# A change to a kernel

A Trainium2 kernel in raw Bass. Each change is traced through the code before it is run; then its result is given, and at the end why.

## The inputs

From the reference program:

~~~python
kernel_name = 'mk_adaln_d1_jaxref_r8_24d72a'
~~~

The reference program's inputs, by name, type and shape:

~~~text
L0_attn_x: float32 [8, 512, 128]
L0_attn_Wqkv: float32 [128, 384]
L0_attn_bqkv: float32 [384]
L0_attn_Wout: float32 [128, 128]
L0_attn_bout: float32 [128]
L0_attn_omega: float32 [2, 16, 8, 32]
L0_attn_quad_nodes: float32 [2]
L0_attn_quad_weights: float32 [2]
L0_ffn_positions: int32 [128]
L0_ffn_theta: float32 [32]
L0_ffn_gamma1: float32 [128]
L0_ffn_gamma2: float32 [128]
L0_ffn_q_w: float32 [128, 1024]
L0_ffn_q_b: float32 [1024]
L0_ffn_k_w: float32 [128, 1024]
L0_ffn_k_b: float32 [1024]
L0_ffn_v_w: float32 [128, 1024]
L0_ffn_v_b: float32 [1024]
L0_ffn_o_w: float32 [1024, 128]
L0_ffn_o_b: float32 [128]
L0_ffn_router_w: float32 [128, 31]
L0_ffn_router_b: float32 [31]
L0_ffn_sh_w1: float32 [128, 128]
L0_ffn_sh_b1: float32 [128]
L0_ffn_sh_w2: float32 [128, 128]
L0_ffn_sh_b2: float32 [128]
L0_ffn_re_w1: float32 [31, 128, 128]
L0_ffn_re_b1: float32 [31, 128]
L0_ffn_re_w2: float32 [31, 128, 128]
L0_ffn_re_b2: float32 [31, 128]
L0_c: float32 [8, 128]
L0_wmod: float32 [128, 768]
~~~

## The kernel

This version passes the check below. Parts that the changes do not touch are left out, as marked.

~~~python
from contextlib import ExitStack
from itertools import count as count_from
import numpy as np
import concourse.bass as bass
from concourse import mybir
F32 = mybir.dt.float32
BF16 = mybir.dt.bfloat16
U32 = mybir.dt.uint32
I32 = mybir.dt.int32
F32R = mybir.dt.float32r
ALU = mybir.AluOpType
ACT = mybir.ActivationFunctionType
# ... lines 13 to 31 left out
SETS = NB * HALF
AUNITS = SETS * TB
# ... lines 34 to 61 left out
def build_block(nc, a, out):
    ctx = ExitStack()
    with ctx:
# ... lines 65 to 68 left out
        bank = [ctx.enter_context(nc.psum_tensor(f"bank{i}", [P, 512], F32)) for i in range(5)]
        pt_banks = ctx.enter_context(nc.psum_tensor("pt_banks", [P, 2, 512], F32))
        bank += [pt_banks[:, 0], pt_banks[:, 1], ctx.enter_context(nc.psum_tensor("bank7", [P, 512], F32))]
# ... lines 72 to 260 left out
        def norm_at(n, first):
            b, r = divmod(n - first, HALF * TB)
            return b if r == 0 and 0 <= b < NB and n < AUNITS else None
        def norm_left(first):
            return [b for b in range(NB) if b * HALF * TB + first >= AUNITS]
# ... lines 266 to 407 left out
        def _(pool):
# ... lines 409 to 447 left out
            for n in range(AUNITS):
# ... lines 449 to 454 left out
                if norm_at(n, N_BIAS) is not None:
# ... lines 456 to 489 left out
            def add_an(b, an=None):
                pool.wait_ge(an_ready, b + 1)
                ab = ao_all[:, b * TB:(b + 1) * TB, :]
                nc.gpsimd.tensor_tensor(ab, ab, t_rows[:, b % 2, :, 0:D] if an is None else an, ALU.add).then_inc(ao_plus, 1)
            x_low(0)
            for u in range(UNITS):
# ... lines 496 to 501 left out
                for k in range(TOPK):
                    if batch_at(u - 1, T_SEND + k) is not None:
                        send(batch_at(u - 1, T_SEND + k), k)
                if batch_at(u - 1, T_TURN) is not None:
# ... lines 506 to 534 left out
        def _(act):
# ... lines 536 to 547 left out
            nc.scalar.activation(root2s, root2s, ACT.Sqrt).then_inc(su_sin, 1)
            act.wait_ge(su_pool, 3)
            act.wait_ge(ln_var, 1)
            nc.scalar.activation(std[:], mv[:, :, 1], ACT.Sqrt, bias=eps_col).then_inc(ln_std, 1)
            def save_h(g):
                act.wait_ge(hT_done, g + 1)
                nc.scalar.activation(h_t, bank[0][:], ACT.Copy).then_inc(hT_ready, 1)
            def save_qkv(g):
                for t in range(TB):
                    act.wait_ge(qkv_done, g * TB + (t + 1))
                    m = nc.scalar.activation(qkv[:, t, :], bank[1 + t][:, 0:3 * D], ACT.Copy)
                m.then_inc(qkv_ready, 1)
                act.wait_ge(qkv_ready, g + 1)
                nc.scalar.activation(sq, qkv[:, :, 0:2 * D], ACT.Square).then_inc(sq_ready, 1)
            def norms(g):
                act.wait_ge(ss_ready, g + 1)
                nc.scalar.activation(ss, ss, ACT.Sqrt).then_inc(nrm_ready, 1)
            def save_qk(g):
                for n, slab in enumerate((slab_q, slab_k)):
                    act.wait_ge(qknT_done, g * 2 + (n + 1))
                    nc.scalar.activation(slab[:, bass.ds(g * SEQ, SEQ)], bank[5 + n][:], ACT.Copy).then_inc(qknT_saved, 1)
            save_h(0)
            save_qkv(0)
            with act.Fori(0, NB - 1) as g:
                save_h(g + 1)
                norms(g)
                act.wait_ge(qkn_ready, g + 1)
                act.wait_ge(v_saved, g + 1)
                save_qkv(g + 1)
                save_qk(g)
            norms(NB - 1)
            save_qk(NB - 1)
            def deviation(b):
                act.wait_ge(a3_var, b + 1)
                if b:
                    act.wait_ge(h2_ready, b)
                nc.scalar.activation(std[:, 0:TB], mv[:, 0:TB, 1], ACT.Sqrt, bias=eps_col).then_inc(a3_std, 1)
            def norm_squares(b):
                act.wait_ge(h2_ready, b + 1)
                if b == 0:
                    act.wait_ge(x_clear, 80)
                if b >= 2:
                    act.wait_ge(xn_ready, b - 1)
                for t in range(TB):
                    at = b % 2 * TB + t
                    m = nc.scalar.activation(slab_x[:, (b * TB + t) * P:(b * TB + t + 1) * P], ao_all[:, b * TB + t, :], ACT.Square,
                                             accum_out=ms[:, at:at + 1])
                m.then_inc(a3_ms, 1)
            def rms_root(b):
                act.wait_ge(a3_ms, b + 1)
                m = ms[:, b % 2 * TB:(b % 2 + 1) * TB]
                nc.scalar.activation(m, m, ACT.Sqrt, bias=eps_col, scale=1.0 / D).then_inc(a3_rms, 1)
            def save_xn(b, turned):
                act.wait_ge(xnT_done, b + 1)
                nc.scalar.activation(slab_x[:, b * SEQ:(b + 1) * SEQ], turned[:], ACT.Copy).then_inc(xnT_saved, 1)
            def feature_exp(f, c):
                s, is_q = divmod(f, 2)
                act.wait_ge(min_done, f * HP + c + 1)
                e = (kf, qf)[is_q][:, s % HALF, c]
                nc.scalar.activation(e, e, ACT.Exp, bias=neg_s).then_inc(exp_done, 1)
            def save_kT(n):
                if unit_of(n)[3] == TB - 1:
                    return
                act.wait_ge(kT_done, states(n))
                nc.scalar.activation(kf_tok[:, n % 2].rearrange("p a b -> p (a b)"), bank[4][:],
                                     ACT.Copy).then_inc(kT_ready, 1)
            def save_o(n):
                act.wait_ge(oT_done, n + 1)
                if n:
                    act.wait_ge(o2_done, n)
                nc.scalar.activation(o_t, o_bank, ACT.Copy).then_inc(oT_ready, 1)
            def save_att(b):
                act.wait_ge(attT_done, b + 1)
                nc.scalar.activation(att_t[b], bank[4][:], ACT.Copy).then_inc(attT_ready, 1)
            act.wait_ge(su_dve, SU_STEPS)
            act.wait_ge(su_sin, 3)
            act.wait_ge(v_saved, NB)
            for f, c in early_clips:
                feature_exp(f, c)
            save_kT(0)
# ... lines 628 to 647 stand in the diff
                    if norm_at(n, N_ROOT):
                        rms_root(norm_at(n, N_ROOT) - 1)
                if norm_at(n, N_SQUARE) is not None:
                    norm_squares(norm_at(n, N_SQUARE))
            act.wait_ge(ld_wqkv, 16)
            nc.scalar.activation(w_src[:, :, 0, :], w_src[:, :, 0, :], ACT.Copy, scale=-0.125).then_inc(w_split, 1)
            save_att(NB - 1)
            act.wait_ge(x1_done, NB)
            act.wait_ge(w_split, 1)
            nc.scalar.activation(w_hl[:, 0].bitcast(F32R), w_src, ACT.Copy).then_inc(w_split, 1)
            deviation(NB - 1)
            rms_root(NB - 2)
            norm_squares(NB - 1)
            rms_root(NB - 1)
            save_xn(NB - 2, bank[0])
            save_xn(NB - 1, bank[1])
            def x_high(b):
                if b >= 2:
                    act.wait_ge(k_done, (b - 1) * PAIR)
                    act.wait_ge(v_done, (b - 1) * PAIR)
                nc.scalar.activation(x_hl[:, b % 2, 0].bitcast(F32R), slab_x[:, b * SEQ:(b + 1) * SEQ], ACT.Copy).then_inc(x_hi, 1)
            def exp_p(u, t, heads=(0, 1)):
                if t == 0 and u >= 2:
                    act.wait_ge(p_inv, u - 1)
                for h in heads:
                    act.wait_ge(s_min, 8 * u + 2 * t + h + 1)
                    pr = prob[t][:, h, :]
                    nc.scalar.activation(pr, pr, ACT.Exp, bias=low[:, t, h:h + 1], scale=-1.0,
                                         accum_out=rsum[:, u % 2, t, h:h + 1]).then_inc(p_exp, 1)
            def save_pt(u, t):
                act.wait_ge(pT_done, 8 * u + 2 * t + 2)
                nc.scalar.activation(pt[:, :, 0:t + 1, t * P:(t + 1) * P],
                                     pt_banks[:, :, 0:(t + 1) * P].rearrange("p h (k q) -> p h k q", q=P),
                                     ACT.Copy).then_inc(pT_ready, 1)
            def save_raw(n, u):
                if u:
                    act.wait_ge((q_part, k_part)[n], u)
                act.wait_ge((q_done, k_done)[n], u + 1)
                nc.scalar.activation(raw[:, 2 * n, :], bank[n][:], ACT.Identity,
                                     bias=bias_qkv[:, u % PAIR, n:n + 1]).then_inc((q_saved, k_saved)[n], 1)
            def t_square(b, t, squared):
                if t == 0:
                    act.wait_ge(o_added, (b + 1) * PAIR)
                    if b:
                        act.wait_ge(an_ready, b)
                    if 2 <= b < NB - 1:
                        act.wait_ge(sent[b % 2], SENT * (b // 2))
                        act.wait_ge(anT_done, b - 1)
                        act.wait_ge(ao_plus, b - 1)
                nc.scalar.activation(squared[:, t], ao_all[:, b * TB + t, :], ACT.Square, accum_out=t_ms[:, t:t + 1]).then_inc(t_msd, 1)
            def t_root(b):
                act.wait_ge(t_msd, (b + 1) * TB)
                nc.scalar.activation(t_ms[:], t_ms[:], ACT.Sqrt, bias=eps_col, scale=1.0 / D).then_inc(t_rms, 1)
            def square_in(u, t):
                b = batch_at(u, T_SQUARE)
                if b is not None:
                    t_square(b, t, t_rows[:, b % 2, :, 0:D])
            def save_an(b):
                act.wait_ge(x_lo, b + 1)
                act.wait_ge(anT_done, b + 1)
                nc.scalar.activation(an_t[:, b, :], bank[int(b == NB - 1)][:], ACT.Copy).then_inc(anT_ready, 1)
            def gate_exp(b):
                act.wait_ge(lg_ready, b + 1)
                nc.scalar.activation(logit, logit, ACT.Exp).then_inc(ex_ready, 1)
            phase_end(act, a_done)
            act.wait_ge(a_done, 5)
            x_high(0)
            for u in range(2):
                save_raw(0, u)
                save_raw(1, u)
            for u in range(UNITS):
                if u:
                    save_pt(u - 1, 2)
                exp_p(u, 0)
                if u + 2 < UNITS:
                    save_raw(0, u + 2)
                if u:
                    save_pt(u - 1, 3)
                exp_p(u, 1)
                square_in(u, 0)
# ... lines 728 to 737 left out
                if batch_at(u, T_SQUARE) is not None:
# ... lines 739 to 741 left out
                if batch_at(u, T_TURN) is not None:
                    save_an(batch_at(u, T_TURN))
                if batch_at(u, T_EXP) is not None:
# ... lines 745 to 797 left out
        def _(pe):
# ... lines 799 to 844 left out
            def turn_k(n):
# ... lines 846 to 849 left out
                if n:
                    pe.wait_ge(kT_ready, states(n - 1))
                    if turned_in(n - 1) is not None:
                        pe.wait_ge(attT_ready, turned_in(n - 1) + 1)
                if n > 1:
                    pe.wait_ge(st_ready, states(n - 2))
                    if turned_in(n - 2) is not None:
# ... lines 857 to 861 left out
                s, _, j, t = unit_of(n)
                if t == 0:
                    pe.wait_ge(kf_ready, s * HP + HP)
                    pe.wait_ge(qw_ready, s * HP + HP)
                if n:
                    pe.wait_ge(aw_ready, 2 * n)
                for c in range(HP):
                    for par in range(2):
                        rs = slice(64 * par, 64 * par + 64)
                        m = mm(bank[5 + par][:, c * P:(c + 1) * P], kf[rs, j, c, t * P:(t + 1) * P], qf[rs, j, c, t * P:(t + 1) * P])
                        if c == HP - 1:
                            m.then_inc(aw_done, 1)
            def values(n):
                s, b, j, t = unit_of(n)
                if n:
                    pe.wait_ge(att_ready, n)
                if t:
                    pe.wait_ge(st_ready, states(n - 1))
                    for slot in range(2):
                        for g in range(4):
                            c, par = divmod(slot * 4 + g, 2)
                            rs = slice(64 * par, 64 * par + 64)
                            mm(o_bank[32 * g:32 * g + 32, slot * P:(slot + 1) * P], state[rs, c, :],
                               qf[rs, j, c, t * P:(t + 1) * P], start=slot == 0, stop=False, skip_group_check=True)
                pe.wait_ge(v_set, b * TB + t + 1)
                pe.wait_ge(aw_ready, 2 * n + 2)
                for slot in range(2):
                    for g in range(4):
                        c, par = divmod(slot * 4 + g, 2)
                        m = mm(o_bank[32 * g:32 * g + 32, slot * P:(slot + 1) * P], v_one[:, t, 4 * c + 2 * j + par, :],
                               att_w[:, n % 2, par, c, :], start=t == 0 and slot == 0, stop=slot == 1, skip_group_check=True)
                m.then_inc(oT_done, 1)
            def new_state(n):
                s, b, j, t = unit_of(n)
                if t == TB - 1:
                    return
                pe.wait_ge(kT_ready, states(min(n + 1, AUNITS - 1)))
                if norm_at(n, N_TURN) is not None:
                    pe.wait_ge(xnT_saved, norm_at(n, N_TURN) + 1)
                if n:
                    pe.wait_ge(st_ready, states(n - 1))
                for c in range(HP):
                    for par in range(2):
                        m = mm(st_new[64 * par:64 * par + 64, c * 9:(c + 1) * 9], kf_tok[:, n % 2, c, 64 * par:64 * par + 64],
                               v_one[:, t, 4 * c + 2 * j + par, 0:9])
                m.then_inc(st_done, 1)
            def turn_o(n):
                pe.wait_ge(oT_ready, n + 1)
                for slot in range(2):
                    m = nc.tensor.transpose(o_bank[:, slot * P:(slot + 1) * P], o_t[:, slot * P:(slot + 1) * P], ident)
                m.then_inc(o2_done, 1)
            def turn_att(b):
                pe.wait_ge(att_ready, (b + 1) * HALF * TB)
                pe.wait_ge(kT_ready, states(min((b + 1) * HALF * TB, AUNITS - 1)))
                pe.wait_ge(st_ready, states((b + 1) * HALF * TB - 1))
                for t in range(TB):
                    m = nc.tensor.transpose(bank[4][:, t * P:(t + 1) * P], att[:, t], ident)
                m.then_inc(attT_done, 1)
            def project(b):
                pe.wait_ge(attT_ready, b + 1)
                pe.wait_ge(st_ready, states(min((b + 1) * HALF * TB, AUNITS - 1)))
                for t in range(TB):
                    m = mm(bank[4][:, t * P:(t + 1) * P], att_t[b][:, t * P:(t + 1) * P], wa_out[:])
                m.then_inc(wo_done, 1)
            def turn_xn(b, to):
                pe.wait_ge(xn_ready, b + 1)
                for t in range(TB):
                    m = nc.tensor.transpose(to[:, t * P:(t + 1) * P], ao_all[:, b * TB + t, :], ident)
                m.then_inc(xnT_done, 1)
            pe.wait_ge(ld_wb, 48)
            for p in range(PAIR):
                m = mm(bank[7][:, 3 * P:4 * P], bias_qkv[:, p, 2:3].to_broadcast([P, P]), wo[:, p, :], start=p == 0, stop=p == PAIR - 1)
            m.then_inc(ob_done, 1)
            pe.wait_ge(qknT_saved, 2 * NB)
            for f in range(3):
                features(f)
            products(0)
            turn_k(0)
            for n in range(AUNITS):
                s, b, j, t = unit_of(n)
# ... lines 942 to 953 stand in the diff
                    pe.wait_ge(kT_ready, states(n))
                    pe.wait_ge(st_ready, states(n - 1))
# ... lines 956 to 964 stand in the diff
            turn_xn(NB - 1, bank[1])
            def project_qk(n, u):
                b, p = divmod(u, PAIR)
                pe.wait_ge(x_lo, b + 1)
                if u:
                    pe.wait_ge((q_saved, k_saved)[n], u)
                if n == 0 and batch_at(u - 3, T_TURN) is not None:
                    pe.wait_ge(anT_ready, batch_at(u - 3, T_TURN) + 1)
                if n == 0 and batch_at(u - 3, T_LOGIT) is not None:
                    pe.wait_ge(lg_read, batch_at(u - 3, T_LOGIT) + 1)
                if n == 0 and batch_at(u - 3, T_RANK) is not None:
                    pe.wait_ge(rank_read, batch_at(u - 3, T_RANK) * 2 + 2)
                if n == 1 and u >= 8:
                    pe.wait_ge(o_added, u - 7)
                for k, (wp, xp) in enumerate(((0, 0), (1, 0), (0, 1))):
                    m = mm(bank[n][:], w_hl[:, wp, p, n, :].bitcast(F32R), x_hl[:, b % 2, xp, :].bitcast(F32R),
                           start=k == 0, stop=k == 2)
                m.then_inc((q_done, k_done)[n], 1)
            def project_v(c):
                half, t = divmod(c, TB)
                b, at = half // 2, half % 2 * TB
                pe.wait_ge(x_lo, b + 1)
                to = bank[(2, 5, 6, 7)[c] if c < TB else 2]
                if c >= TB:
                    pe.wait_ge(v_ready, c)
                if c >= TB:
                    pe.wait_ge(inv_saved, c - TB + 1)
                for k, (xp, wp) in enumerate(((0, 0), (0, 1), (1, 0))):
                    m = mm(to[:], x_hl[:, b % 2, xp, t * P:(t + 1) * P].bitcast(F32R),
                           w_hl[:, wp, at:at + TB, 2, :].bitcast(F32R), start=k == 0, stop=k == 2)
                m.then_inc(v_done, 1)
            def scores(u, t):
                par = u % 2
                heads = [(slice(64 * h, 64 * h + 64), bank[3 + h][:, score_cols(t)]) for h in range(2)]
                if t != 1 and (u or t):
                    pe.wait_ge(s_min, 8 * u + 2 * t)
                if t == 0:
                    pe.wait_ge(q_ready, u + 1)
                    pe.wait_ge(k_ready, u + 1)
                    for rs, out in heads:
                        mm(out, q_rot[rs, par, 0:P], k_rot[rs, par, 0:P]).then_inc(s_done, 1)
                    return
                pe.wait_ge(qk_lo, u * 2 + 2)
                for n, (qp, kp) in enumerate(((0, 0), (0, 1), (1, 0))):
                    for rs, out in heads:
                        m = mm(out, q_hl[rs, par, qp, t * P:(t + 1) * P].bitcast(F32R),
                               k_hl[rs, par, kp, 0:(t + 1) * P].bitcast(F32R), start=n == 0, stop=n == 2)
                        if n == 2:
                            m.then_inc(s_done, 1)
            def turn(u, t):
                if u or t:
                    pe.wait_ge(pT_ready, 4 * u + t)
                else:
                    pe.wait_ge(v_ready, TB)
                for h in range(2):
                    pe.wait_ge(p_exp, 8 * u + 2 * t + h + 1)
                    for k in range(t + 1):
                        m = nc.tensor.transpose(bank[5 + h][:, k * P:(k + 1) * P],
                                                prob[t][:, h, k * P:(k + 1) * P], ident)
                    m.then_inc(pT_done, 1)
            def turn_inverse(u):
                pe.wait_ge(p_inv, u + 1)
                pe.wait_ge(v_ready, min(u + TB, UNITS))
                nc.tensor.transpose(bank[2][0:2 * TB, 0:P], rinv[:, u % 2].rearrange("p t h -> p (t h)"), ident).then_inc(inv_done, 1)
            def context(u):
                par = u // TB % 2
                pe.wait_ge(v_ready, u // TB * TB + TB)
                pe.wait_ge(pT_ready, 4 * u + 4)
                if u:
                    pe.wait_ge(c_ready, u)
                for k in range(TB):
                    for h in range(2):
                        at = (u % TB * 2 + h) * 64
                        m = mm(bank[7][64 * h:64 * h + 64, k * P:SEQ], v_sb[:, par, k, at:at + 64],
                               pt[:, h, k, k * P:SEQ], start=k == 0, stop=k == TB - 1)
                m.then_inc(c_done, 1)
            def output(o, to=bank[1]):
                g, t = divmod(o, TB)
                pe.wait_ge(c_ready, g * TB + TB)
                pe.wait_ge(k_saved, min(o + 8, UNITS))
# ... lines 1045 to 1050 left out
            def turn_an(b, to, an=None):
# ... lines 1052 to 1054 left out
                for t in range(TB):
                    m = nc.tensor.transpose(to[:, t * P:(t + 1) * P], t_rows[:, b % 2, t, 0:D] if an is None else an[:, t], ident)
# ... lines 1057 to 1073 left out
            def routing(u):
                for first, work_on in ((T_TURN, turn_an), (T_LOGIT, logits), (T_RANK, ranks)):
                    b = batch_at(u, first)
                    if b is not None:
# ... lines 1078 to 1192 left out
        def _(dve):
# ... lines 1194 to 1228 left out
            def moments(first, tiles, chain, at, var):
                for t in range(tiles):
                    m = v.bn_stats(stats[:, t, :], x_all[:, t, :] if first is None else one(x_all, first + t))
# ... lines 1232 to 1288 left out
                batch(g)
            squares(NB - 1)
            unit_qk(NB - 1)
            dve.wait_ge(su_sin, 2)
            link(v.tensor_scalar(rope[:, 1, :], rope[:, 1, :], const[:, C_SIGN:C_SIGN + 1], None, ALU.mult), su_dve, SU_STEPS - 1)
            link(v.tensor_scalar(bias_qkv[:, :, 0], bias_qkv[:, :, 0], -0.125, None, ALU.mult), su_dve, SU_STEPS)
            dve.wait_ge(ob_done, 1)
            v.tensor_tensor(rows[:, R_OB:R_OB + D], rows[:, R_OB:R_OB + D], bank[7][:, 3 * P:4 * P], ALU.add)
            dve.wait_ge(v_saved, NB)
            dve.wait_ge(su_sin, 3)
            def clip_above(f, c):
                s, is_q = divmod(f, 2)
                dve.wait_ge(feat_done, f * HP + HP)
                v.tensor_scalar((kf, qf)[is_q][:, s % HALF, c], bank[c][:], root2s, top, ALU.mult, ALU.min).then_inc(min_done, 1)
            def residual(b):
                dve.wait_ge(wo_done, b + 1)
                link(v.tensor_tensor(gated[b], bank[4][:].rearrange("p (t d) -> p t d", t=TB),
                                     mod_all[:, b:b + 1, 2, :].to_broadcast([P, TB, D]), ALU.mult), x1_link, b + 1)
                xb = x_all[:, b * TB:(b + 1) * TB, :]
                v.tensor_tensor(xb, xb, gated[b], ALU.add).then_inc(x1_done, 1)
            def mask(n):
                for par in range(2):
                    dve.wait_ge(aw_done, 2 * n + (par + 1))
                    v.tensor_tensor(att_w[:, n % 2, par], bank[5 + par][:].rearrange("p (c q) -> p c q", q=P),
                                    mask_a.unsqueeze(1).to_broadcast([P, HP, P]), ALU.mult).then_inc(aw_ready, 1)
            def add_state(n):
                if unit_of(n)[3] == TB - 1:
                    return
                dve.wait_ge(st_done, states(n))
                new = st_new.rearrange("p (c k) -> p c k", k=9)
                if unit_of(n)[3] == 0:
                    m = v.tensor_copy(state[:, :, 0:9], new)
                else:
                    m = v.tensor_tensor(state[:, :, 0:9], state[:, :, 0:9], new, ALU.add)
                m.then_inc(st_ready, 1)
            def divide(n):
                _, _, j, t = unit_of(n)
                dve.wait_ge(o2_done, n + 1)
                if turned_in(n) is not None:
                    dve.wait_ge(attT_done, turned_in(n) + 1)
                o2 = o_bank.rearrange("p (h k) -> p h k", k=32)
                link(v.tensor_scalar(den[:], o2[:, :, AHD], 1e-6, None, ALU.max), att_link, 2 * n + 1)
                link(v.reciprocal(den[:], den[:]), att_link, 2 * n + 2)
                v.tensor_tensor(att[:, t].rearrange("p (c w r d) -> p w c r d", w=HALF, r=2, d=AHD)[:, j],
                                o2[:, :, 0:AHD].rearrange("p (c r) d -> p c r d", r=2),
                                den[:].rearrange("p (c r) -> p c r", r=2).unsqueeze(3).to_broadcast([P, HP, 2, AHD]),
                                ALU.mult).then_inc(att_ready, 1)
            in_norm = count_from(1)
            def statistics(b):
                dve.wait_ge(x1_done, b + 1)
                for t in range(TB):
                    m = v.bn_stats(stats[:, t, :], x_all[:, b * TB + t, :])
                m.then_inc(a3_dve, 1)
                wait_apart(dve, a3_dve, next(in_norm))
                for t in range(TB):
                    m = v.bn_aggr(mv[:, t, :], stats[:, t, :])
                m.then_inc(a3_var, 1)
            def norm_first(b):
                dve.wait_ge(a3_std, b + 1)
                link(v.reciprocal(std[:, 0:TB], std[:, 0:TB]), a3_dve, next(in_norm))
                for t in range(TB):
                    m = v.scalar_tensor_tensor(ao_all[:, b * TB + t, :], x_all[:, b * TB + t, :], mv[:, t, 0:1], mod_all[:, b, 4, :],
                                               ALU.subtract, ALU.mult)
                link(m, a3_dve, next(in_norm))
            def norm_second(b):
                for t in range(TB):
                    m = v.scalar_tensor_tensor(ao_all[:, b * TB + t, :], ao_all[:, b * TB + t, :], std[:, t:t + 1], mod_all[:, b, 3, :],
                                               ALU.mult, ALU.add)
                m.then_inc(h2_ready, 1)
            def norm_scale(b):
                dve.wait_ge(a3_rms, b + 1)
                m4 = ms[:, b % 2 * TB:(b % 2 + 1) * TB]
                link(v.reciprocal(m4, m4), a3_dve, next(in_norm))
                for t in range(TB):
                    m = v.scalar_tensor_tensor(ao_all[:, b * TB + t, :], ao_all[:, b * TB + t, :], m4[:, t:t + 1], rows[:, R_G1:R_G1 + D],
                                               ALU.mult, ALU.mult)
                m.then_inc(xn_ready, 1)
            for f, c in early_clips:
                clip_above(f, c)
            mask(0)
# ... lines 1369 to 1391 stand in the diff
            norm_second(NB - 1)
            norm_scale(NB - 2)
            dve.wait_ge(w_split, 2)
            v.tensor_tensor(w_hl[:, 1, :, 2].bitcast(F32R), w_src[:, :, 2], w_hl[:, 0, :, 2], ALU.subtract)
            norm_scale(NB - 1)
            phase_end(dve, a_done)
            dve.wait_ge(a_done, 5)
            def rotate(which, u):
                dve.wait_ge((q_swapped, k_swapped)[which], u * 64 + 64)
                if u:
                    dve.wait_ge((q_ready, k_ready)[which], u)
                k = slice(2 * which, 2 * which + 2)
                v.tensor_tensor(part[:, k, :], raw[:, k, :], rope[:], ALU.mult).then_inc(
                    (q_part, k_part)[which], 1)
            def high_part(which, u):
                dve.wait_ge((q_ready, k_ready)[which], u + 1)
                v.tensor_copy((q_hl, k_hl)[which][:, u % 2, 0].bitcast(F32R), (q_rot, k_rot)[which][:, u % 2, :]
                              ).then_inc(qk_hi, 1)
            def minimum(u, t):
                for h in range(2):
                    dve.wait_ge(s_done, 8 * u + 2 * max(t, 1) + h + 1)
                    if u:
                        dve.wait_ge(pT_done, 8 * u + 2 * t + h - 7)
                    n = (t + 1) * P
                    v.tensor_tensor_reduce(out=prob[t][:, h, :], in0=bank[3 + h][:, score_cols(t)], in1=mask_b[:, SEQ - n:SEQ],
                                           scale=1.0, scalar=3e38, op0=ALU.add, op1=ALU.min,
                                           accum_out=low[:, t, h:h + 1]).then_inc(s_min, 1)
            def invert(u):
                dve.wait_ge(p_exp, 8 * u + 8)
                if u >= 2:
                    dve.wait_ge(inv_done, u - 1)
                v.reciprocal(rinv[:, u % 2], rsum[:, u % 2]).then_inc(p_inv, 1)
            def save_inverse(u):
                dve.wait_ge(inv_done, u + 1)
                if u:
                    dve.wait_ge(rb_in, u * 48)
                v.tensor_copy(rinv_t[:], bank[2][0:2 * TB, 0:P]).then_inc(inv_saved, 1)
            def save_v(c):
                half, t = divmod(c, TB)
                dve.wait_ge(v_done, c + 1)
                if half >= 2:
                    dve.wait_ge(c_done, (half - 1) * TB)
                v.tensor_copy(v_sb[:, half % 2, t, :], bank[(2, 5, 6, 7)[c] if c < TB else 2][:]).then_inc(v_ready, 1)
            def scale_context(u):
                dve.wait_ge(c_done, u + 1)
                dve.wait_ge(rb_in, u * 48 + 48)
                if u >= PAIR:
                    dve.wait_ge(o_done, (u - PAIR) // TB * TB + TB)
                v.tensor_tensor(ctx_t[:, u % PAIR, :], bank[7][:], rb_sb, ALU.mult).then_inc(c_ready, 1)
            def add_output(o, at=bank[1]):
                g, t = divmod(o, TB)
                dve.wait_ge(o_done, o + 1)
                d = ao_all[:, g // 2 * TB + t, :]
                v.tensor_tensor(d, d, at[:, 0:P], ALU.add).then_inc(o_added, 1)
            step = count_from(1)
            def routing_constants():
                for bank_of in gate_banks:
                    v.memset(bank_of.rearrange("p (t e) -> p t e", e=NE)[:, :, NE - 1], 1.0)
                v.memset(chosen[:, :, NE - 1:NE], 0.0)
                v.memset(ones_bf, 1.0)
                v.tensor_tensor(before_bf, mask_a, ident, ALU.subtract).then_inc(t_set, 1)
                link(v.tensor_reduce(p_col, mask_a, AX, ALU.add), t_dve, next(step))
                link(v.tensor_scalar(p_col, p_col, -1.0, float(P), ALU.mult, ALU.add), t_dve, next(step))
                link(v.tensor_scalar(p3_col, p_col, float(TOPK), None, ALU.mult), t_dve, next(step))
                link(v.tensor_scalar(p3k, const[:, C_IOTA:C_IOTA + TOPK], p3_col, None, ALU.add), t_dve, next(step))
                for k in range(TOPK):
                    v.tensor_scalar(ids[:, k], const[:, C_IOTA:C_IOTA + TB], float(TOPK * P), p3k[:, k:k + 1], ALU.mult, ALU.add)
                v.tensor_scalar(region, const[:, C_EIOTA:C_EIOTA + NE], float(ROWS), None, ALU.mult)
                link(v.tensor_scalar(filled, const[:, C_EIOTA:C_EIOTA + NE], float(ROWS), None, ALU.mult), t_dve, next(step))
            def make_an(b, an=None):
                dve.wait_ge(t_rms, b + 1)
                link(v.reciprocal(t_ms[:], t_ms[:]), t_dve, next(step))
                for t in range(TB):
                    m = v.scalar_tensor_tensor(t_rows[:, b % 2, t, 0:D] if an is None else an[:, t], ao_all[:, b * TB + t, :], t_ms[:, t:t + 1],
                                               rows[:, R_G2:R_G2 + D], ALU.mult, ALU.mult)
                m.then_inc(an_ready, 1)
            def logit_bias(b, at):
                dve.wait_ge(lg_done, b + 1)
                link(v.tensor_tensor(logit, at[:, 0:TB * NE].rearrange("p (t e) -> p t e", e=NE)[:, :, 0:NR],
                                     rows[:, R_RB:R_RB + NR].unsqueeze(1).to_broadcast([P, TB, NR]), ALU.add), lg_read, b + 1)
# ... lines 1472 to 1513 left out
            def routing(u):
                if u == 3:
                    routing_constants()
                for first, work_on in ((T_AN, make_an), (T_SOFT, affinities), (T_PICK, pick), (T_CHOOSE, choose)):
                    if batch_at(u, first) is not None:
                        work_on(batch_at(u, first))
                for first, work_on in ((T_LOGIT, logit_bias), (T_RANK, destinations)):
                    if batch_at(u, first) is not None:
# ... lines 1522 to 1706 left out
~~~

## The check

Each version is built for the chip and then run in the instruction-level simulator with its race detector on. The run must end, and the outputs must be finite and agree with the reference within bounds. A version can fail by a data race, a semaphore race, a deadlock, NaN or inf, wrong values, a read of memory that it has not written, or a refusal by the build. The simulator fills memory that was never written with NaN and refuses most reads of bytes that still belong to an earlier tile. The race detector takes semaphore waits and drains, with what follows from them, as order. Queue order serves between TensorE's matmuls and transposes, except in the row-tile case below; on another engine it does not order a compute instruction's write after an earlier compute instruction's read, whatever the distance. It also counts as data races, when nothing orders them, two engines on one PSUM bank and 32-partition quadrant, reads included; two matmuls from different row tiles of one tiling mode into one bank and quadrant; and two Pool instructions in which different Q7 cores both read or both write the same 16 partitions, the cores being counted from each operand's start partition. A wait on an engine's compute instruction covers its earlier compute instructions. Most reads of SBUF or PSUM bytes last written under another tensor's name are refused, padding included.

## Change 1, to the kernel above

~~~diff
--- before.py
+++ after.py
@@ -628,20 +628,14 @@
             for n in range(AUNITS):
                 s, b, j, t = unit_of(n)
                 clips = clipped_in(n)
-                if t % 2 == 1:
-                    for f, c in clips[:1]:
-                        feature_exp(f, c)
                 if turned_in(n) is not None:
                     save_att(turned_in(n))
                 if n + 1 < AUNITS:
                     save_kT(n + 1)
                 if norm_at(n, N_TURN) is not None:
                     save_xn(norm_at(n, N_TURN), bank[4])
-                if t % 2 == 0:
-                    for f, c in clips[:1]:
-                        feature_exp(f, c)
                 save_o(n)
-                for f, c in clips[1:]:
+                for f, c in clips:
                     feature_exp(f, c)
                 if norm_at(n, N_ROOT) is not None:
                     deviation(norm_at(n, N_ROOT))
@@ -942,12 +936,14 @@
                 i = turned_in(n)
                 if n + 1 < AUNITS:
                     products(n + 1)
-                if i is not None:
-                    turn_att(i)
+                if n:
+                    turn_o(n - 1)
                 if t == 0 and s + 1 < SETS:
                     features(2 * (s + 1) + 1)
                 if t == 2 and s + 2 < SETS:
                     features(2 * (s + 2))
+                if i is not None:
+                    turn_att(i)
                 if n + 1 < AUNITS:
                     turn_k(n + 1)
                 if norm_at(n, N_TURN) is not None:
@@ -956,9 +952,9 @@
                     turn_xn(norm_at(n, N_TURN), bank[4])
                 values(n)
                 new_state(n)
-                turn_o(n)
                 if i is not None:
                     project(i)
+            turn_o(AUNITS - 1)
             turn_att(NB - 1)
             project(NB - 1)
             turn_xn(NB - 2, bank[0])
@@ -1369,23 +1365,21 @@
             for n in range(AUNITS):
                 t = n % TB
                 clips = clipped_in(n)
-                if t % 2 == 1:
-                    for f, c in clips[:1]:
-                        clip_above(f, c)
+                if n:
+                    divide(n - 1)
                 if n + 1 < AUNITS:
                     mask(n + 1)
-                if t % 2 == 0:
-                    for f, c in clips[:1]:
-                        clip_above(f, c)
+                for f, c in clips[:1]:
+                    clip_above(f, c)
                 add_state(n)
                 for f, c in clips[1:]:
                     clip_above(f, c)
-                divide(n)
                 if turned_in(n) is not None:
                     residual(turned_in(n))
                 for first, work_on in ((N_STATS, statistics), (N_FIRST, norm_first), (N_SECOND, norm_second), (N_SCALE, norm_scale)):
                     if norm_at(n, first) is not None:
                         work_on(norm_at(n, first))
+            divide(AUNITS - 1)
             residual(NB - 1)
             statistics(NB - 1)
             norm_first(NB - 1)
~~~

### Trace

1. Hunks in order.
 - ACT loop: every `feature_exp` of iteration n moves behind `save_o(n)`. Touches kf/qf, `exp_done`, `min_done`, `o_t`.
 - PE loop, first hunk: `turn_o(n - 1)` enters after `products(n + 1)`; `turn_att(i)` moves behind the `features` calls. Touches `o_bank`, bank[4], `oT_ready`, `o2_done`, `attT_done`.
 - PE loop, second hunk: `turn_o(n)` leaves the end of the iteration; `turn_o(AUNITS - 1)` follows the loop.
 - DVE loop: `divide(n - 1)` leads the iteration, `clip_above` of `clips[:1]` always follows `mask(n + 1)`, and `divide(AUNITS - 1)` follows the loop. Touches `den`, `att`, `att_link`, `att_ready`, `min_done`.

2. First trips, looking for a cycle.
 - n=0: PE runs `products(1)`, which waits `aw_ready` 2 from `mask(0)` before the DVE loop. No `turn_o`. `values(0)` needs no `att_ready` and waits `aw_ready` 2. ACT `save_o(0)` waits `oT_done` 1. DVE skips `divide`, then runs `mask(1)` and `add_state(0)`.
 - n=1: PE `products(2)` waits `aw_ready` 4 (`mask(1)`, DVE trip 0). `turn_o(0)` waits `oT_ready` 1 (`save_o(0)`, ACT trip 0). DVE `divide(0)` waits `o2_done` 1, just produced. `values(1)` waits `att_ready` 1, from that `divide(0)`. ACT `save_o(1)` waits `oT_done` 2 and `o2_done` 1, both from PE trip 1.
 - In general PE trip n needs DVE up to `divide(n-1)`, first in DVE trip n, and that needs only `turn_o(n-1)`, placed earlier in PE trip n. `mask(n+1)` behind it needs `products(n+1)`, earlier still. No cycle in this core.

3. Does the batch turn block? `divide` overwrites `att[:, t]` and waits `attT_done` only where `turned_in(n)` is set, while `turn_att(b)` waits `att_ready` `(b + 1) * HALF * TB`. `project` waits for the state of that same index. This fits `turned_in(n) = b` at n = 8(b+1), if HALF is 2 and TB is 4; the function itself is left out.
 At n=8, PE order is `products(9)`, `turn_o(7)`, `features`, `turn_att(0)`. `turn_att(0)` waits `att_ready` 8, from `divide(7)` at the head of DVE trip 8, which waits `o2_done` 8 from `turn_o(7)`, now ahead of `turn_att`. The order is the one needed. ACT `save_att(0)` opens trip 8 and waits only `attT_done` 1; `oT_ready` 8 came from ACT trip 7. No block.

4. Is `att` overwritten before it is turned? After `divide(7)` the next writer is `divide(8)`, in DVE trip 9, which waits `attT_done` 1 by `if turned_in(n) is not None`, evaluated with n=8 inside `divide`. Closed by that wait.

5. `o_bank` hazards. `values(n)` writes; `save_o(n)` reads after `oT_done` n+1; `turn_o(n)` writes after `oT_ready` n+1; `divide(n)` reads after `o2_done` n+1; `values(n+1)` writes after `att_ready` n+1. The chain is intact over the trip boundary: no two engines are on this region at once. The relative order of accumulating writes there is also unchanged (values, transposes, values), so the clearing of written-bits is as before. Between `new_state(n)` and `turn_o(n)` there now lie `project` (bank[4]), `products` (banks 5 and 6) and the loop head. The location of `st_new` is left out; the waits of `new_state` on `kT_ready` and `xnT_saved` fit bank[4]. Even on another bank, `values(n)`, `new_state(n)`, `turn_o(n)` keep their order.

6. `o_t` and `den` are single. `save_o(n)` overwrites `o_t` after `pe` finished `turn_o(n-1)` by `act.wait_ge(o2_done, n)`. `divide(n)` overwrites `den`, read by the last `tensor_tensor` of `divide(n-1)`. DVE queue order does not serve here, but `o2_done` n+1 follows from `oT_ready`, `oT_done` and `values(n)`, which waited `att_ready` n. That closes it.

7. bank[4] at n=8. `turn_att(0)` waits `kT_ready` states(8) and `st_ready` states(7), so earlier readers are out. `turn_k(9)` follows and waits `attT_ready` 1 through `turned_in(n - 1)`. `new_state(8)` waits `kT_ready` states(9). `project(0)` waits `st_ready` states(8), hence `add_state(8)`. It used to run after `turn_o(8)`, whose wait on `oT_ready` 9 is not one of bank[4]'s. Does bank[4] need that wait? Its ACT reader `save_kT(9)` is covered by the waits in `new_state(8)`, which does not return early at t=0. Closed.

8. `features` ahead of `turn_att`: can it overtake a reader? It is still behind `products(n+1)` and `values(n-1)`. At t=2 `features(2*(s+2))` leads to a clip that overwrites kf[s % 2]; the last products of set s, t=3, are issued just before, and `turn_k` for t=2 was issued at trip t=1. `save_kT` skips t=3; the same return inside `turn_k` is left out, and its place relative to `features` is unchanged either way. At t=0 the q clip overwrites qf of set s-1, last read by `values(4s-1)`, in the trip before. `feat_done` covers both. It no longer covers `turn_att`, but the clip writes kf/qf, not `att`.

9. Can the late clips block `features` or `products`? `features` runs at even t only, where the old DVE order already put `clips[:1]` behind `mask(n+1)`. The new leading `divide(n-1)` depends on `turn_o(n-1)`, ahead of `features` on PE. At odd t, `clips[:1]` moves behind `mask(n+1)`, which at t=3 needs `products` of the next set and its `kf_ready`/`qw_ready`. Could a t=3 clip feed that set? `features` at t=2 reuses the feature banks, so the q clips of set s+1 must be emptied by then; t=3 clips belong to set s+2. Lists of `clipped_in` and the waits of `features` are left out, but this ordering by banks settles it as far as printed.

10. ACT: exps after `save_o(n)` need `values(n)`. The last q exps of set s+1 fall by trip t=2 on the argument of step 9, and `products` of that set is in trip t=3, behind `values` of t=2. `exp_done` order is unchanged because the lists are still walked in order. Reads of kf by PE go through `kf_ready`, so the lost precedence of exp over `save_o` is used by nobody printed.

11. Norm work. DVE trip m ends with the norm calls, which now precede `divide(m)`. If `norm_first` waited on an ACT `deviation` of trip m+1, a cycle would arise through `values(m+1)`. `deviation` takes `a3_var` and feeds `norm_first`, so a root at or before the first-norm trip causes none: `save_o(m)` needs only `divide(m-1)`, at the head of DVE trip m. The N_ constants are left out. `turn_xn` waits `xn_ready` from an earlier DVE trip, which now needs less than before.

12. Tail. PE `turn_o(AUNITS-1)` waits `oT_ready` AUNITS from the last ACT trip. DVE `divide(AUNITS-1)` gives `att_ready` AUNITS. `turn_att(NB-1)` waits exactly that; `save_att` and `residual` follow. Each index is divided and turned once, so `att_link` and `o2_done` counts still match.

13. Pool's waits in its loop are left out. A Pool wait on `att_ready` or `o2_done` is now met one trip later, and only such a wait feeding the next `products` would close a cycle.

14. Weighing: no fault found in the printed lines. The riskiest new access is `divide(n-1)` across the batch turn, closed by `attT_done` in `divide` and by `turn_o` placed ahead of `turn_att`. The residual risk is a deadlock through unprinted Pool waits or norm constants. The forecast is a pass.

Verdict before the run: it passes the check (chance of passing: 83 in 100).

### Result

The version passed the check. It also gave the right result on a Trainium2 chip.

## Why change 1 passed

A near version failed with a data race:

~~~text
PsumBankConflict: PSUM bank conflict (core 0): DVE READ(bank7) and the earlier PE WRITE(bank7) both use PSUM bank 7, partitions 0-31, and nothing orders them: the earlier instruction is PE instruction #252 and engine DVE is only synchronized with PE instructions through #242.
Prior Instruction I-8540 :  PE Matmult out=[dt.float32@bank7_set+128:[[512, 128], [1, 128]]] in=[dt.float32@const_set:[[1345, 128], [1, 128]], dt.float32@spare_set+128:[[256, 128], [1, 128]]] start_tensor_calc=True stop_tensor_calc=True is_transpose=True tile_size=(128, 128) tile_position=(0, 0)  update:S[a2_o2_done]++1
[cut]
~~~

From that version to this one:

~~~diff
--- before.py
+++ after.py
@@ -953,5 +953,4 @@
                 values(n)
                 new_state(n)
-                turn_o(n)
                 if i is not None:
                     project(i)
~~~

The easiest break is the `o_bank` handshake. `divide(n)` may read `o_bank` once `dve.wait_ge(o2_done, n + 1)` passes, which is right only if each index is turned back once. Moving the call as `turn_o(n - 1)` into the next trip therefore requires removing `turn_o(n)` from the end of the trip. With `turn_o(AUNITS - 1)` after the loop, every index then has one increment.

The near version kept that line. `turn_o(0)` ran at the end of trip 0 and again in trip 1 after `products(2)`, so the first run satisfied `divide(0)`'s wait for 1 while the second could still write the bank. The message fits: the write is a transpose updating `a2_o2_done`, #252, and DVE is ordered only through #242. Eight matmuls of `products(2)` plus two transposes make ten. The DVE read is not named; likely it is `divide(0)`. The rule on two engines in one bank and quadrant is stated by the check, the message and the Trainium skill's PSUM page.

In the passing version `turn_o(n)` waits `oT_ready`, `divide(n)` waits that single `o2_done`, and `values(n + 1)` waits `att_ready` n + 1, so the engines alternate.

The trace in hindsight. The forecast was right. Step 5 decided it, with the single-count remark in step 12: "Each index is divided and turned once". No conclusion proved false here, but the general line of step 2 is too narrow: on a batch trip `project` also waits `st_ready` for the same index, so PE trip 8 needs the DVE as far as `add_state(8)`, as step 7 says, and not only `divide(7)`; `add_state(8)` needs `new_state(8)`, which is ahead of `project(0)`, so no cycle follows. Steps 9 and 10 rested on the unprinted lists of `clipped_in` and an argument from the feature banks; step 11 on the unprinted N_ constants; step 13 on unprinted Pool waits; step 3 inferred `turned_in`; step 5 left the place of `st_new` open. The pass settles the deadlock doubts of steps 9, 11 and 13 for this build, and shows that no race detected in the simulator hid behind step 5 or 10.

To carry over. When a producer call moves across a loop trip, check that the old call is gone and the last index is peeled, so that a counted semaphore still rises once per index: a second run lets the reader's wait pass before the last write.
